# A change to a kernel

A Trainium2 kernel in raw Bass. Each change is traced through the code before it is run; then its result is given, and at the end why.

## The inputs

From the reference program:

~~~python
kernel_name = 'mk_rec_standalone_d1_rec_r8_d56f49'
~~~

The reference program's inputs, by name, type and shape:

~~~text
r_feature_vals: float32 [1024, 39]
r_feature_ids: int32 [1024, 39]
L0_rec_emb: float32 [125000, 16]
L0_rec_bias_emb: float32 [125000, 1]
L0_rec_cin_W0: float32 [200, 1521]
L0_rec_cin_b0: float32 [200]
L0_rec_cin_W1: float32 [200, 3900]
L0_rec_cin_b1: float32 [200]
L0_rec_cin_W2: float32 [200, 3900]
L0_rec_cin_b2: float32 [200]
L0_rec_dnn_W0: float32 [400, 624]
L0_rec_dnn_b0: float32 [400]
L0_rec_dnn_W1: float32 [400, 400]
L0_rec_dnn_b1: float32 [400]
L0_rec_fc_W: float32 [1, 800]
L0_rec_fc_b: float32 [1]
~~~

## The kernel

This version passes the check below. Parts that the changes do not touch are left out, as marked.

~~~python
from contextlib import ExitStack
import concourse.bass as bass
from concourse import mybir
P = 128
BATCH = 1024
FIELDS = 39
DIM = 16
VOCAB = 125000
EMB_COLS = DIM + 1
OUTS = 200
HID = 100
DNN = 400
TILES = BATCH // P
CHUNKS = TILES * DIM
SHIFTS = FIELDS // 2 + 1
PAIRS = SHIFTS * FIELDS
K_LAYER = [PAIRS, HID * FIELDS, HID * FIELDS]
KT = [-(-(k + 1) // P) for k in K_LAYER]
COL0 = [2 * OUTS * sum(KT[:n]) for n in range(3)]
QUARTER = 32
H_QUARTER = HID // 4
Q_COLS = QUARTER * KT[1]
GROUP = 4
# ... lines 24 to 34 left out
H_MAIN = 96
M_MAIN = 31
# ... lines 37 to 39 left out
BLOCK_M = 8
LAST_T = KT[1] - 1
SPARE = 24
L0_ROWS = 3 * FIELDS
L0_SLOTS = KT[0] + 1
# ... lines 45 to 47 left out
PRING, DRING, BANKS = 3, 4, 3
def layer_of(kind, g):
    return g // 2 if kind == "P" else 1 + g // 6
def tiles_of(kind, g):
    if kind == "P":
        return range(GROUP * (g % 2), min(GROUP * (g % 2) + GROUP, KT[0] if g < 2 else KT[1]))
    return range(2 * GROUP + GROUP * (g % 6), min(3 * GROUP + GROUP * (g % 6), KT[1]))
def present(i):
    if not isinstance(i, int):
        return (0, 1, 2)
    return tuple(n for n in range(3) if 0 <= i + 1 - n <= LAST)
def step_order(i):
    return [g for g in ORDER if layer_of(*g) in present(i)]
def p_num(i, k):
    if not isinstance(i, int):
        return i * 6 + k
    first = {-1: 0, 0: 2, CHUNKS - 1: 6 * (CHUNKS - 1) - 2, CHUNKS: 6 * CHUNKS - 6}
    return first.get(i, 6 * i) + k
def d_num(i, d):
    if not isinstance(i, int):
        return i * 12 + (d - 6)
    return d if i == 0 else 12 * i - 6 + d if i < CHUNKS else 12 * CHUNKS - 12 + d
def p_slot(i, k):
    return p_num(i, k) % PRING if isinstance(i, int) else k % PRING
def d_slot(i, d):
# ... lines 73 to 78 stand in the diff
    with ExitStack() as ctx:
        def sb(name, shape, dt):
            return ctx.enter_context(nc.sbuf_tensor(name, shape, dt))
        def sem(name):
            return ctx.enter_context(nc.semaphore(name))
        W = sb("W", [P, 2 * OUTS * sum(KT)], F32R)
        xrep = sb("xrep", [P, 2, KT[1], P], F32)
        l0x = sb("l0x", [P, L0_SLOTS, P], F32)
        prod_p = sb("prod_p", [P, PRING, GROUP * P], F32)
        xhi_p = sb("xhi_p", [P, PRING, GROUP * P], F32R)
        xlo_p = sb("xlo_p", [P, PRING, GROUP * P], F32R)
        xhi_d = sb("xhi_d", [P, DRING, GROUP * P], F32R)
        xlo_d = sb("xlo_d", [P, DRING, GROUP * P], F32R)
        raw = sb("raw", [P, FIELDS * EMB_COLS], F32)
        xin = sb("xin", [P, DIM, XT_COLS], F32)
        xt = sb("xt", [P, DIM, 2, QUARTER], F32)
        val = sb("val", [P, TILES * FIELDS], F32)
        idi = sb("idi", [P, TILES * FIELDS], I32)
        idx = sb("idx", [P, FIELDS], I32)
        fbias = sb("fbias", [P, TILES * FIELDS], F32)
        ident = sb("ident", [P, P], F32)
        fcw = sb("fcw", [P, 2 * OUTS + DNN], F32)
        fcb = sb("fcb", [P, 1], F32)
        hbuf = [sb("hbuf1", [P, P], F32), sb("hbuf2", [P, P], F32)]
        hrep_s = [sb("hrep_s1", [P, P], F32), sb("hrep_s2", [P, P], F32)]
        acc_lo = sb("acc_lo", [P, 3, OUTS], F32)
        spent = sb("spent", [P, OUTS], F32)
        part = sb("part", [P, 3 * CHUNKS], F32)
        dense_part = sb("dense_part", [P, TILES], F32)
# ... lines 108 to 119 stand in the diff
        dx_hi = [W[:, at + s * NK * P:at + (s + 1) * NK * P] for s in range(3)]
        at += 3 * NK * P
        dx_lo = [W[:, at + s * NK * P:at + (s + 1) * NK * P] for s in range(3)]
        assert at + 3 * NK * P <= COL0[2]
        dh_hi = [W[:, s * 4 * P:(s + 1) * 4 * P] for s in range(2)]
        dh_lo = [W[:, (2 + s) * 4 * P:(3 + s) * 4 * P] for s in range(2)]
        assert 16 * P <= COL0[1]
        dense_bias = l0x[:].rearrange("p s n -> p (s n)")[:, 0:2 * DNN]
        even, uneven = [xrep[:, n, :, :].rearrange("p t n -> p (t n)") for n in range(2)]
        dx = [xin[:].rearrange("p d x -> p (d x)")[:, 0:NK * P], xt[:].rearrange("p d j s -> p (d j s)")[:, 0:NK * P]]
        dx += [uneven[:, k * NK * P:(k + 1) * NK * P] for k in range(6)]
        D0_AT, D1_AT = BLOCK_M * P, BLOCK_M * P + NK * DNN
        assert 2 * DNN <= D0_AT and D1_AT <= 3 * BLOCK_M * P and D1_AT + 2 * DNN <= KT[1] * P
        D_PIECES = [(0, 3, D0_AT), (3, NK, D0_AT + 3 * DNN), (NK, NK + 2, 0), (NK + 2, DKT, 3 * BLOCK_M * P)]
        def dense_raw(a, b, at):
            return even[:, at:at + (b - a) * DNN].rearrange("p (k o) -> p k o", o=DNN)
        dense_h = [prod_p[:, s, :] for s in range(2)]
        dense_spent = acc_lo[:].rearrange("p n o -> p (n o)")[:, 0:DNN]
        acc = [ctx.enter_context(nc.psum_tensor(f"acc{n}", [P, 512], F32)) for n in range(3)]
        hrep = [ctx.enter_context(nc.psum_tensor(f"hrep{n + 1}", [P, 4, P], F32)) for n in range(2)]
        prod_d = [ctx.enter_context(nc.psum_tensor(f"prod_d{n}", [P, GROUP * P], F32)) for n in range(BANKS)]
        def dram(name, shape):
            return nc.dram_tensor(name, shape, F32, kind="Internal").ap()
        xs = dram("xs", (CHUNKS, M_ALL, P))
        lin_ab = dram("lin_ab", (KT[0] * P, OUTS))
        lin_ba = dram("lin_ba", (KT[0] * P, OUTS))
        lin = [None, dram("lin1", (HID * FIELDS, OUTS)), dram("lin2", (HID * FIELDS, OUTS))]
        dense_in = x_store.rearrange("a b -> (a b)").rearrange("(k r n) -> k r n", k=TILES, n=P)
        s_small = sem("small_loaded")
        s_fc = sem("fc_loaded")
# ... lines 150 to 158 stand in the diff
        s_xt0 = sem("first_inputs_turned")
        s_x0 = sem("first_inputs_stored")
        s_pairs = sem("first_pairs_laid_out")
        s_pt = sem("first_pairs_turned")
        s_l0c = sem("first_layer0_inputs")
        s_ids = sem("ids_step")
# ... lines 165 to 168 left out
        s_xin = sem("inputs_scaled")
# ... lines 170 to 185 left out
        s_hbuf = [sem("h1_taken"), sem("h2_taken")]
# ... lines 187 to 206 left out
        s_out = sem("output_stored")
        block = ctx.enter_context(nc.Block())
        def weights(layer):
            return W[:, COL0[layer]:COL0[layer] + KT[layer] * 2 * OUTS].rearrange(
                "p (k two o) -> p k two o", two=2, o=OUTS)
# ... lines 212 to 217 stand in the diff
        ODD = KT[1] - 3
# ... lines 219 to 237 stand in the diff
            for q in range(4):
                rows = lin[layer][used * q:used * (q + 1), :]
                engine.dma_start(rows[0:full * QUARTER, :].rearrange("(t s) o -> s t o", s=QUARTER),
                                 src[QUARTER * q:QUARTER * (q + 1), 0:full, :]).then_inc(s_lin[layer], 16)
                engine.dma_start(rows[full * QUARTER:used, :],
                                 src[QUARTER * q:QUARTER * q + used - full * QUARTER, full, :]).then_inc(
                                     s_lin[layer], 16)
        def load_weights(engine, layer, src):
            engine.wait_ge(s_lin[layer], 16 * LIN_DMAS[layer])
            to, rest = raw_weights(layer, 0, ODD), odd[layer]
            rows = lin[layer].rearrange("(h m) o -> h m o", m=FIELDS)
            s = s_w[layer]
            engine.dma_start(to[0:H_MAIN, :, :], rows[0:H_MAIN, 0:ODD, :]).then_inc(s, 16)
            engine.dma_start(rest[0:H_MAIN, 0:2, :], rows[0:H_MAIN, ODD:LAST_T, :]).then_inc(s, 16)
            for e in range(3):
                engine.dma_start(to[H_MAIN:P, BLOCK_M * e:BLOCK_M * (e + 1), :],
                                 rows[QUARTER * e:QUARTER * (e + 1), M_MAIN:FIELDS, :]).then_inc(s, 16)
            for i in range(4):
                engine.dma_start(to[H_MAIN + i:P:4, SPARE:ODD, :],
                                 rows[H_MAIN + i, 0:QUARTER, :].rearrange("(j t) o -> j t o", t=4)).then_inc(s, 16)
            engine.dma_start(rest[H_MAIN:P - 4, 0, :],
                             rows[H_MAIN:HID, QUARTER:FIELDS, :].rearrange("i j o -> j i o")).then_inc(s, 16)
            bias = H_QUARTER * FIELDS
            engine.dma_start(rest[P - 4:P - 3, 0, :],
                             src[bias % QUARTER:bias % QUARTER + 1, bias // QUARTER, :]).then_inc(s, 16)
            engine.dma_start(rest[H_MAIN:P, 1, :], rows[64:H_MAIN, LAST_T, :]).then_inc(s, 16)
            engine.dma_start(rest[:, 2, :],
                             rows[0:64, LAST_T, :].unsqueeze(0).broadcast_to([2, 64, OUTS])).then_inc(s, 16)
        @block.sync
        def _(sp):
            def waited():
# ... lines 269 to 279 stand in the diff
                        sp.dma_start(
                            xs[bass.ds(first + at, count), QUARTER * j:QUARTER * j + n,
                               QUARTER * q:QUARTER * (q + 1)].rearrange("d c b -> c d b"),
                            xt[QUARTER * q:QUARTER * q + n, at:at + count, j, :]).then_inc(done, 16)
            def store_inputs(tile):
# ... lines 285 to 287 left out
            def store_dense_inputs(tile):
                sp.wait_ge(s_xs, tile * 128 + 128)
                waited()
                sp.dma_start(dense_in[bass.ds(tile, 1), :, :].rearrange("k (d m) n -> (k d) m n", m=FIELDS),
                             xs[bass.ds(tile * DIM, DIM), 0:FIELDS, :]).then_inc(s_din, 16)
            def field_rows(c, at, count):
                return xs[bass.ds(c, 1), at:at + count, :].rearrange("c m n -> (c m n)")
            def load_layer0(c):
                for j in range(3):
                    x = field_rows(c, 0, M_ALL)
                    sp.dma_start(l0x[FIELDS * j:FIELDS * (j + 1), 0, :],
                                 bass.AP(tensor=x.tensor, offset=x.offset, ap=[[P, FIELDS], [1, P]])).then_inc(
                                     s_l0x, 16)
                    x = field_rows(c, KT[0] * j, FIELDS)
                    sp.dma_start(l0x[FIELDS * j:FIELDS * (j + 1), 1:L0_SLOTS, :],
                                 bass.AP(tensor=x.tensor, offset=x.offset,
                                         ap=[[P, FIELDS], [P, KT[0]], [1, P]])).then_inc(s_l0x, 16)
            def load_block(c, buf, e):
                n = min(BLOCK_M, M_MAIN - BLOCK_M * e)
                t0 = BLOCK_M * e
                sp.dma_start(xrep[0:H_MAIN, buf, t0:t0 + n, :].rearrange("p t n -> p (t n)"),
                             field_rows(c, t0, n).partition_broadcast(H_MAIN)).then_inc(s_xblk[e], 16)
                if e < 3:
                    sp.dma_start(xrep[H_MAIN:P, buf, t0:t0 + BLOCK_M, :].rearrange("p t n -> p (t n)"),
                                 field_rows(c, M_MAIN, BLOCK_M).partition_broadcast(QUARTER)).then_inc(
                                     s_xblk[e], 16)
                else:
# ... lines 315 to 322 left out
                    sp.dma_start(xrep[H_MAIN:P, buf, SPARE + 5, :],
                                 field_rows(c, LAST_T, 1).partition_broadcast(QUARTER)).then_inc(s_xblk[e], 16)
            def step(i, buf):
# ... lines 326 to 333 left out
                load_block(i + 1, buf, 1)
# ... lines 335 to 337 left out
                load_block(i + 1, buf, 2)
# ... lines 339 to 341 left out
                load_block(i + 1, buf, 0)
                if full:
                    sp.wait_ge(s_prod_d, d_num(i, 11) + 1)
                    waited()
                load_block(i + 1, buf, 3)
# ... lines 347 to 359 stand in the diff
            load_weights(sp, 2, w2)
            sp.wait_ge(s_xt, 1)
            store_rows(0, EARLY, DIM - EARLY, s_xs)
            store_dense_inputs(0)
            step(1, 0)
            with sp.Fori(0, TILES - 1) as k:
                for j in range(DIM):
# ... lines 367 to 370 left out
                    step(k * DIM + (j + 2), (j + 1) % 2)
            for i in range(2 + DIM * (TILES - 1), LAST):
                step(i, (i + 1) % 2)
# ... lines 374 to 376 left out
            def load_dense(tile):
                to = dx[tile].rearrange("p (t n) -> p t n", n=P)
                sp.dma_start(to[:, 0:whole, :],
                             dense_in[tile, 0:whole * P, :].rearrange("(t p) n -> p t n", p=P)).then_inc(s_dx[tile], 16)
                sp.dma_start(to[0:rest, whole, :], dense_in[tile, whole * P:DENSE_K[0], :]).then_inc(s_dx[tile], 16)
# ... lines 382 to 385 left out
            for a, b, at in D_PIECES[0:2]:
                sp.dma_start(dense_raw(a, b, at), d0[:, a:b, :]).then_inc(s_draw[0], 16)
            sp.wait_ge(s_prod_p, p_num(LAST, 5) + 1)
            sp.wait_ge(s_prod_d, d_num(LAST, 11) + 1)
            for a, b, at in D_PIECES[2:4]:
                sp.dma_start(dense_raw(a, b, at), d1[:, a - NK:b - NK, :]).then_inc(s_draw[1], 16)
# ... lines 392 to 399 left out
        def _(pool):
            def waited():
                pool.sem_inc(s_mark, 1)
            def copy_idx(tile, nth):
                nc.gpsimd.tensor_copy(idx[:], idi[:, bass.ds(tile * FIELDS, FIELDS)]).then_inc(s_idx, 1)
                pool.wait_ge(s_idx, nth)
                waited()
            def gather(m):
                nc.gpsimd.indirect_dma_start(
                    out=raw[:, m * EMB_COLS:(m + 1) * EMB_COLS], out_offset=None, in_=table,
                    in_offset=bass.IndirectOffsetOnAxis(ap=idx[:, m:m + 1], axis=0)).then_inc(s_gather, 16)
            def scale(tile, reuse):
# ... lines 412 to 419 left out
                nc.gpsimd.tensor_tensor(xin[:, :, 0:FIELDS], rows[:, 0:DIM, :],
                                        v.unsqueeze(1).broadcast_to([P, DIM, FIELDS]), ALU.mult).then_inc(s_xin, 1)
                nc.gpsimd.tensor_tensor(xin[:, :, FIELDS:M_ALL], rows[:, 0:DIM, 0:more],
                                        v[:, 0:more].unsqueeze(1).broadcast_to([P, DIM, more]),
                                        ALU.mult).then_inc(s_xin, 1)
                nc.gpsimd.tensor_tensor(fbias[:, bass.ds(tile * FIELDS, FIELDS)], rows[:, DIM, :], v,
                                        ALU.mult).then_inc(s_xin, 1)
                pool.wait_ge(s_xin, 3 * tile + 3)
                waited()
            def product(i, par, k):
                n, layer, tiles = p_num(i, k), layer_of("P", k), tiles_of("P", k)
# ... lines 431 to 438 left out
                elif k == 4:
                    l, count = spread_of(i, 2)
                    pool.wait_ge(s_hrep[l], count * 2 - 1)
                if some(n - 2):
                    pool.wait_ge(s_lo_p, n - 2)
                a, count = tiles[0], len(tiles)
                to = prod_p[:, p_slot(i, k), 0:count * P].rearrange("p (t n) -> p t n", n=P)
# ... lines 446 to 451 left out
            def low(i, k):
                n, slot, cols = p_num(i, k), p_slot(i, k), len(tiles_of("P", k)) * P
                pool.wait_ge(s_hi_p, n + 1)
                nc.gpsimd.tensor_tensor(xlo_p[:, slot, 0:cols], prod_p[:, slot, 0:cols],
                                        xhi_p[:, slot, 0:cols].bitcast(F32), ALU.subtract).then_inc(s_lo_p, 1)
            def p_groups(i):
                return [g for kind, g in step_order(i) if kind == "P"]
            def step(i, par, ahead, rows=()):
                mine = p_groups(i)
                for at, k in enumerate(mine):
                    for m in rows[at * len(rows) // len(mine):(at + 1) * len(rows) // len(mine)]:
                        gather(m)
                    if at + 1 < len(mine):
                        product(i, par, mine[at + 1])
                    elif ahead is not None:
# ... lines 467 to 471 left out
            def gathers(j):
                n = (j - FREE_AT - 1) % DIM
                if j != FREE_AT:
                    for m in range(sum(COUNTS[0:n]), sum(COUNTS[0:n + 1])):
                        gather(m)
            nc.gpsimd.memset(ident[:], 0.0).then_inc(s_ident, 1)
            pool.wait_ge(s_ident, 1)
            nc.gpsimd.affine_select(out=ident[:], in_=ident[:], compare_op=ALU.not_equal, fill=1.0, base=0,
                                    pattern=[[-1, P]], channel_multiplier=1).then_inc(s_ident, 1)
# ... lines 481 to 492 stand in the diff
            product(0, 0, 0)
# ... lines 494 to 500 stand in the diff
            low(0, 2)
            for m in range(4, 7):
                gather(m)
            product(1, 1, 0)
            low(0, 3)
            for m in range(7, 9):
                gather(m)
            step(1, 1, 0, range(9, BEFORE))
            with pool.Fori(0, TILES - 1) as k:
                for j in range(DIM):
# ... lines 511 to 514 left out
                    step(k * DIM + (j + 2), j % 2, 0)
            for i in range(2 + DIM * (TILES - 1), CHUNKS):
                step(i, i % 2, p_groups(i + 1)[0])
            step(CHUNKS, 0, None)
            pool.wait_ge(s_lo_p, p_num(CHUNKS, 5) + 1)
            nc.gpsimd.memset(prod_p[:, 0:2, DNN:GROUP * P], 0.0).then_inc(s_dpad, 1)
            def dense_weights_low(n):
                a, b, at = D_PIECES[n]
                pool.wait_ge(s_dwhi, n + 1)
                nc.gpsimd.tensor_tensor(dense_w[:, a:b, 1, :], dense_raw(a, b, at),
                                        dense_w[:, a:b, 0, :].bitcast(F32), ALU.subtract).then_inc(s_dwlo, 1)
            dense_weights_low(0)
            dense_weights_low(1)
            for tile in range(TILES):
# ... lines 529 to 533 left out
                nc.gpsimd.tensor_tensor(dx_lo[s], dx[tile], dx_hi[s].bitcast(F32), ALU.subtract).then_inc(s_dxlo, 1)
        @block.tensor
        def _(pe):
            def split_tile(bank, hi, lo, w, first, last):
                pe.matmul(bank[:, 0:2 * OUTS], hi, w, start=first, stop=last, skip_group_check=True)
                return pe.matmul(bank[:, 0:OUTS], lo, w[:, 0:OUTS], start=False, stop=last, skip_group_check=True)
            def multiply(i, kind, g):
# ... lines 541 to 546 left out
                    pe.wait_ge(s_lo_d, d_num(i, g) + 1)
                    slot, hi_ring, lo_ring, done = d_slot(i, g), xhi_d, xlo_d, s_mm_d
                first, last = (kind, g) in (("P", 0), ("D", 0), ("D", 6)), (kind, g) in (("P", 1), ("P", 3), ("D", 11))
                bank = bank_of(layer, c)
                if first and bank is not acc[layer]:
                    pe.wait_ge(s_hbuf[0], CHUNKS)
# ... lines 553 to 559 stand in the diff
                    start, end = first and n == 0, last and t == tiles[-1]
                    if layer > 0 and t == LAST_T:
                        mm = pe.matmul(bank[:, 0:2 * OUTS], hi, w, start=start, stop=end,
                                       skip_group_check=True)
                    else:
                        mm = split_tile(bank, hi, lo, w, start, end)
                mm.then_inc(done, 1)
            def turn(l, c, i):
                pe.wait_ge(s_hbuf[l], c + 1)
                if not isinstance(c, int) or c > 0:
                    pe.wait_ge(s_prod_d, d_num(i, 5 + 6 * l) + 1)
                pe.transpose(hrep[l][:, 0, :], hbuf[l][:], ident[:]).then_inc(s_turn[l], 1)
            def turn_last():
                pe.wait_ge(s_hbuf[1], CHUNKS)
                pe.wait_ge(s_prod_d, d_num(LAST, 5) + 1)
                pe.transpose(hrep[0][:, 0, :], hbuf[1][:], ident[:]).then_inc(s_turn[0], 1)
            def step(i):
                layers = present(i)
                for kind, g in step_order(i):
                    multiply(i, kind, g)
                    if (kind, g) == ("D", 8) and layers == (1, 2):
                        turn_last()
                    if (kind, g) == ("P", 3) and 2 in layers and 0 in layers:
                        turn(0, i + 1, i)
                    if (kind, g) == ("D", 1) and isinstance(i, int) and i == 1:
                        turn(1, 0, 0)
                    if (kind, g) == ("D", 10) and 1 in layers and 0 in layers:
                        turn(1, i, i)
# ... lines 588 to 594 stand in the diff
            pe.wait_ge(s_pad, 1)
            first_inputs(0, (prod_d[0], prod_d[1]))
            first_inputs(1, (prod_d[2], acc[2]))
            multiply(-1, "P", 0)
            multiply(-1, "P", 1)
# ... lines 600 to 602 left out
            multiply(0, "D", 0)
            multiply(0, "D", 1)
            multiply(0, "P", 2)
            multiply(0, "D", 2)
            multiply(0, "D", 3)
            turn(0, 1, 0)
            multiply(0, "D", 4)
            multiply(0, "D", 5)
            multiply(0, "P", 3)
            step(1)
            with pe.Fori(2, LAST - 1) as i:
                step(i)
            step(LAST - 1)
# ... lines 616 to 667 left out
        def _(act):
            def load_layer0_weights():
                act.wait_ge(s_lin[0], 16 * LIN_DMAS[0])
                act.wait_ge(s_pad, 1)
                for to, src in zip(raw0, (lin_ab, lin_ba)):
                    for j in range(3):
                        n = min(KT[0], SHIFTS - KT[0] * j)
                        act.dma_start(to[FIELDS * j:FIELDS * (j + 1), 0:n, :],
                                      src[KT[0] * FIELDS * j:KT[0] * FIELDS * j + n * FIELDS, :].rearrange(
                                          "(t a) o -> a t o", a=FIELDS)).then_inc(s_w[0], 16)
                act.dma_start(raw0[0][L0_ROWS:L0_ROWS + 1, 0, :], lin_ab[PAIRS:PAIRS + 1, :]).then_inc(s_w[0], 16)
            def split_weights(layer, n):
                a, b = PIECES[layer][n]
                if layer == 0:
                    act.wait_ge(s_wsum, 1)
                else:
                    act.wait_ge(s_w[layer], 16 * W_DMAS[layer])
                nc.scalar.activation(weights(layer)[:, a:b, 0, :], raw_weights(layer, a, b), ACT.Copy).then_inc(s_whi, 1)
            def high(i, kind, g):
                cols = len(tiles_of(kind, g)) * P
                if kind == "P":
# ... lines 689 to 692 left out
                    nc.scalar.activation(xhi_p[:, slot, 0:cols], prod_p[:, slot, 0:cols], ACT.Copy).then_inc(s_hi_p, 1)
                else:
# ... lines 695 to 698 left out
                    nc.scalar.activation(xhi_d[:, slot, 0:cols], prod_d[d_bank(i, g)][:, 0:cols],
                                         ACT.Copy).then_inc(s_hi_d, 1)
            def low_copy(layer, c, i):
# ... lines 702 to 705 left out
                if some(c):
                    act.wait_ge(s_acc[layer], c)
                nc.scalar.activation(acc_lo[:, layer, :], bank_of(layer, c)[:, OUTS:2 * OUTS],
                                     ACT.Copy).then_inc(s_acclo[layer], 1)
            def take(l, c):
# ... lines 711 to 720 stand in the diff
                    act.wait_ge(s_turn[0], CHUNKS + 1)
                    act.wait_ge(s_prod_p, p_num(LAST, 3) + 1)
                else:
                    act.wait_ge(s_turn[l], c + 1)
                    if some(c):
                        act.wait_ge(s_prod_p, p_num(i, 3 + 2 * l) + 1)
                h = hrep[l][:, 0, :]
                nc.scalar.activation(hrep_s[l][0:H_MAIN, :], h[0:H_MAIN, :], ACT.Copy)
                nc.scalar.activation(hrep_s[l][H_MAIN:P, :], h[0:QUARTER, :], ACT.Copy).then_inc(s_hrep[l], 1)
                nc.scalar.activation(hrep[l][0:H_MAIN, 2:4, :],
                                     h[0:H_MAIN, :].unsqueeze(1).broadcast_to([H_MAIN, 2, P]), ACT.Copy)
                nc.scalar.activation(hrep[l][H_MAIN:P, 3, :], h[QUARTER:2 * QUARTER, :], ACT.Copy)
                nc.scalar.activation(hrep[l][H_MAIN:P, 2, :], h[2 * QUARTER:3 * QUARTER, :], ACT.Copy)
# ... lines 734 to 736 left out
            def step(i):
                layers = present(i)
                p_groups = p_groups_of(i)
                for kind, g in step_order(i):
                    if kind == "D":
# ... lines 742 to 766 left out
                    if (kind, g) == ("D", 8) and layers == (1, 2):
                        take(1, i)
                    if (kind, g) == ("D", 9) and layers == (1, 2):
                        spread(1, i, i)
                    if (kind, g) == ("D", 6) and layers == (2,):
                        low_copy(2, i - 2, i - 1)
                    if (kind, g) == ("D", 8) and layers == (2,):
# ... lines 774 to 776 left out
            def dense_weights_high(n):
                a, b, at = D_PIECES[n]
                act.wait_ge(s_draw[n // 2], 32)
                act.wait_ge(s_mm_p, p_num(LAST, 3) + 1)
                nc.scalar.activation(dense_w[:, a:b, 0, :], dense_raw(a, b, at), ACT.Copy).then_inc(s_dwhi, 1)
            def dense_high(tile):
                act.wait_ge(s_dx[tile], 32)
                if tile >= 3:
                    act.wait_ge(s_da, tile - 2)
                nc.scalar.activation(dx_hi[tile % 3], dx[tile], ACT.Copy).then_inc(s_dxhi, 1)
            act.dma_start(lin_ab.rearrange("(t p) o -> p t o", p=P), w0_ab).then_inc(s_lin[0], 16)
# ... lines 788 to 807 stand in the diff
            high(0, "D", 3)
            take(0, 1)
            high(0, "P", 3)
            high(0, "D", 4)
            high(0, "D", 5)
            spread(0, 1, 0)
            high(1, "P", 0)
            step(1)
            with act.Fori(2, LAST - 1) as i:
                step(i)
            step(LAST - 1)
            step(LAST)
            step(CHUNKS)
# ... lines 821 to 827 left out
            for tile in range(TILES):
# ... lines 829 to 831 left out
                nc.scalar.activation(dense_h[tile % 2][:, 0:DNN], acc[1 + tile % 2][:, 0:DNN],
                                     ACT.Relu).then_inc(s_dh, 1)
# ... lines 834 to 838 left out
                nc.scalar.activation(dh_hi[tile % 2], prod_d[tile % 2][:], ACT.Copy).then_inc(s_dhhi, 1)
        @block.vector
        def _(dve):
            def table_rows(cols, to, nth):
                f, n = idf[:, cols], neg[:, cols]
                if nth > 0:
                    dve.wait_ge(s_ids, nth)
                nc.vector.tensor_copy(f, idi[:, cols]).then_inc(s_ids, 1)
                dve.wait_ge(s_ids, nth + 1)
                nc.vector.tensor_scalar(n, f, 0.0, float(VOCAB), ALU.is_lt, ALU.mult).then_inc(s_ids, 1)
                dve.wait_ge(s_ids, nth + 2)
                nc.vector.tensor_tensor(f, f, n, ALU.add).then_inc(s_ids, 1)
                dve.wait_ge(s_ids, nth + 3)
                nc.vector.tensor_scalar(to, f, 0.0, float(VOCAB - 1), ALU.max, ALU.min).then_inc(s_ids, 1)
# ... lines 853 to 870 stand in the diff
                nc.vector.tensor_tensor(xin[:, a:b, 0:FIELDS], rows[:, a:b, :],
                                        v.unsqueeze(1).broadcast_to([P, b - a, FIELDS]), ALU.mult).then_inc(done, 1)
                nc.vector.tensor_tensor(xin[:, a:b, FIELDS:M_ALL], rows[:, a:b, 0:more],
                                        v[:, 0:more].unsqueeze(1).broadcast_to([P, b - a, more]),
                                        ALU.mult).then_inc(done, 1)
            def first_biases():
                rows = raw[:].rearrange("p (m d) -> p d m", d=EMB_COLS)
                nc.vector.tensor_tensor(fbias[:, 0:FIELDS], rows[:, DIM, :], val[:, 0:FIELDS],
                                        ALU.mult).then_inc(s_xin, 1)
            def turn(a, b, done):
                nc.vector.transpose(xt[:, a:b, :, :].rearrange("p d j s -> p (d j) s"),
                                    xin[:, a:b, :].rearrange("p d (j s) -> p (d j) s", s=QUARTER)).then_inc(done, 1)
            def turn_inputs(tile):
                dve.wait_ge(s_xin, tile * 3 + 3)
# ... lines 885 to 891 stand in the diff
                nc.vector.tensor_copy(to[:, 1:L0_SLOTS, :, :], bass.AP(
                    tensor=x.tensor, offset=x.offset,
                    ap=[x.ap[0], [1, KT[0]], [KT[0], 3], [1, FIELDS]])).then_inc(s_pairs, 1)
            def first_layer0(c, banks):
                if c > 0:
                    dve.wait_ge(s_prod_p, 2 * c)
                for n, bank in enumerate(banks):
                    dve.wait_ge(s_pt, 2 * c + n + 1)
                    nc.vector.tensor_copy(l0x[0:L0_ROWS, 4 * n:4 * n + 4, :].rearrange("p s n -> p (s n)"),
                                          bank[0:L0_ROWS, :]).then_inc(s_l0c, 1)
            def split_weights(layer, pieces):
                for n in pieces:
                    a, b = PIECES[layer][n]
                    done = W_DONE[layer] - len(PIECES[layer]) + n + 1
                    dve.wait_ge(s_whi, done)
                    src, hi, lo = raw_weights(layer, a, b), weights(layer)[:, a:b, 0, :], weights(layer)[:, a:b, 1, :]
                    if layer > 0 and a == ODD:
                        nc.vector.tensor_tensor(lo[64:P, 2, :], hi[64:P, 2, :].bitcast(F32),
                                                hi[64:P, 2, :].bitcast(F32), ALU.subtract)
                        nc.vector.tensor_tensor(lo[0:64, 2, :], src[0:64, 2, :], hi[0:64, 2, :].bitcast(F32),
                                                ALU.subtract)
                        src, hi, lo = src[:, 0:2, :], hi[:, 0:2, :], lo[:, 0:2, :]
                    nc.vector.tensor_tensor(lo, src, hi.bitcast(F32), ALU.subtract).then_inc(s_wlo, 1)
            def product(i, par, d):
                n, layer, tiles = d_num(i, d), layer_of("D", d), tiles_of("D", d)
# ... lines 917 to 923 left out
                a, count = tiles[0], len(tiles)
                to = prod_d[d_bank(i, d)][:, 0:count * P].rearrange("p (t n) -> p t n", n=P)
# ... lines 926 to 932 left out
            def low(i, d):
                n, slot, bank = d_num(i, d), d_slot(i, d), prod_d[d_bank(i, d)]
                count = len(tiles_of("D", d))
# ... lines 936 to 943 left out
            def evacuate(layer, c):
# ... lines 945 to 950 left out
                nc.vector.scalar_tensor_tensor(
                    out=spent[:, 0:n], in0=bank[:, o:o + n], scalar=0.0, in1=fcw[:, f:f + n],
                    op0=ALU.max, op1=ALU.mult,
                    accum_out=part[:, bass.ds(c + layer * CHUNKS, 1)]).then_inc(s_dot[layer], 1)
            def d_groups(i):
                return [g for kind, g in step_order(i) if kind == "D"]
            def step(i, par, ahead):
                layers, mine = present(i), d_groups(i)
                for at, d in enumerate(mine):
# ... lines 960 to 964 left out
                    if isinstance(i, int) and i == 1 and d in W2_AT:
                        split_weights(2, [W2_AT[d]])
# ... lines 967 to 978 left out
            dve.wait_ge(s_w[0], 16 * W_DMAS[0])
            nc.vector.tensor_tensor(raw0[0], raw0[0], raw0[1], ALU.add).then_inc(s_wsum, 1)
            split_weights(0, [0])
            dve.wait_ge(s_small, 16)
            dve.wait_ge(s_gather, 16 * FIELDS)
            first_scale(0, EARLY, s_xin0)
            dve.wait_ge(s_xin0, 2)
            lay_out_pairs(0)
# ... lines 987 to 1001 stand in the diff
            low(0, 0)
            split_weights(1, [3])
# ... lines 1004 to 1009 stand in the diff
            product(0, 0, 5)
            low(0, 3)
            low(0, 4)
            low(0, 5)
            product(1, 1, 0)
            product(1, 1, 1)
            step(1, 1, [0, 1])
            with dve.Fori(0, TILES - 1) as k:
                for j in range(DIM):
                    if j == 9:
                        turn_inputs(k + 1)
                    step(k * DIM + (j + 2), j % 2, [0, 1])
            for i in range(2 + DIM * (TILES - 1), CHUNKS):
                step(i, i % 2, d_groups(i + 1)[0:2])
            step(CHUNKS, 0, [])
            evacuate(2, LAST)
            dve.wait_ge(s_dbias, 32)
            def dense_first_sum(tile):
                bank = acc[1 + tile % 2][:, 0:DNN]
                dve.wait_ge(s_da, tile + 1)
                nc.vector.tensor_tensor(bank, bank, dense_bias[:, 0:DNN], ALU.add).then_inc(s_dasum, 1)
            def dense_hidden_low(tile):
                dve.wait_ge(s_dhhi, tile + 1)
                nc.vector.tensor_tensor(dh_lo[tile % 2], prod_d[tile % 2][:], dh_hi[tile % 2].bitcast(F32),
                                        ALU.subtract).then_inc(s_dhlo, 1)
# ... lines 1035 to 1051 left out
            dve.wait_ge(s_xin, 3 * TILES)
# ... lines 1053 to 1068 left out
def kernel(**inputs):
# ... lines 1070 to 1108 left out
    args = [nc.dram_tensor(n, v.shape, mybir.dt.from_np(v.dtype), kind="ExternalInput").ap()
            for n, v in arrays.items()]
    args.append(nc.dram_tensor("scores", (BATCH,), F32, kind="ExternalOutput").ap())
# ... lines 1112 to 1115 left out
~~~

## The check

Each version is built for the chip and then run in the instruction-level simulator with its race detector on. The run must end, and the outputs must be finite and agree with the reference within bounds. A version can fail by a data race, a semaphore race, a deadlock, NaN or inf, wrong values, a read of memory that it has not written, or a refusal by the build. The simulator fills memory that was never written with NaN and refuses most reads of bytes that still belong to an earlier tile.

## Change 1, to the kernel above

~~~diff
--- before.py
+++ after.py
@@ -73,6 +73,26 @@
     return d_num(i, d) % DRING if isinstance(i, int) else (d + 2) % DRING
 def d_bank(i, d):
     return d_num(i, d) % BANKS if isinstance(i, int) else d % BANKS
+def w1_runs():
+    runs = []
+    for k in range(24):
+        e, g = k // 8, k % 8
+        at = {}
+        for m in range(FIELDS):
+            if m < M_MAIN - 1:
+                at[m] = (QUARTER * e + g, m)
+            elif m >= M_MAIN:
+                at[m] = (H_MAIN + g, BLOCK_M * e + m - M_MAIN)
+            else:
+                at[m] = (QUARTER * e + g, LAST_T) if e < 2 else (H_MAIN + g, LAST_T - 1)
+        for m in range(FIELDS):
+            r = k * FIELDS + m
+            if runs and r % QUARTER and runs[-1][4] == k and at[m] == (runs[-1][2], runs[-1][3] + runs[-1][1]):
+                runs[-1][1] += 1
+            else:
+                runs.append([r, 1, *at[m], k])
+    return [tuple(r[0:4]) for r in runs]
+W1_RUNS = w1_runs()
 def some(n):
     return not isinstance(n, int) or n > 0
 def rec_kernel(nc, x_store, vals, ids, table, w0_ab, w0_ba, w1, w2, d0, d0_b, d1, d1_b, fc_w, fc_b, out):
@@ -108,12 +128,18 @@
         sums = sb("sums", [P, 4 * TILES], F32)
         total = sb("total", [P, 3 * TILES], F32)
         score = sb("score", [P, TILES], F32)
-        odd = [None, sb("odd1", [P, 3, OUTS], F32), sb("odd2", [P, 3, OUTS], F32)]
+        odd = [None, None, sb("odd2", [P, 3, OUTS], F32)]
         idf = prod_p[:, 0, 0:TILES * FIELDS]
         neg = prod_p[:, 1, 0:TILES * FIELDS]
         both = xrep[:].rearrange("p b t n -> p (b t n)")
-        raw0 = [both[:, n * KT[0] * OUTS:(n + 1) * KT[0] * OUTS].rearrange("p (k o) -> p k o", o=OUTS)
-                for n in range(2)]
+        raw1 = both[:, 0:KT[1] * OUTS].rearrange("p (k o) -> p k o", o=OUTS)
+        at = KT[1] * OUTS
+        assert at + KT[0] * OUTS <= 2 * KT[1] * P
+        raw0 = [prod_p[:].rearrange("p s n -> p (s n)")[:, 0:KT[0] * OUTS], both[:, at:at + KT[0] * OUTS]]
+        raw0 = [r.rearrange("p (k o) -> p k o", o=OUTS) for r in raw0]
+        pairs = [both[:, at:at + L0_SLOTS * L0_ROWS],
+                 prod_p[:].rearrange("p s n -> p (s n)")[:, GROUP * P:GROUP * P + L0_SLOTS * L0_ROWS]]
+        pairs = [x.rearrange("p (s r) -> p s r", r=L0_ROWS) for x in pairs]
         dense_w = W[:, COL0[1]:COL0[1] + DKT * 2 * DNN].rearrange("p (k two o) -> p k two o", two=2, o=DNN)
         NK = len(ROWS[FIRST])
         at = COL0[1] + DKT * 2 * DNN
@@ -150,9 +176,11 @@
         s_lin = [sem(f"weights_in_rows{n}") for n in range(3)]
         s_w = [sem(f"weights_loaded{n}") for n in range(3)]
         s_pad = sem("pads_set")
+        s_ones = sem("ones_set")
         s_wsum = sem("w0_summed")
         s_whi = sem("weights_high")
         s_wlo = sem("weights_low")
+        s_wlo1 = sem("second_piece_of_w1_low")
         s_ident = sem("ident_set")
         s_ids_in = sem("ids_loaded")
         s_xin0 = sem("first_inputs_scaled")
@@ -212,6 +240,8 @@
         def raw_weights(layer, a, b):
             if layer == 0:
                 return raw0[0][:, a:b, :]
+            if layer == 1:
+                return raw1[:, a:b, :]
             if a >= ODD:
                 return odd[layer][:, a - ODD:b - ODD, :]
             return weights(layer)[:, a:b, 1, :].bitcast(F32)
@@ -219,19 +249,42 @@
         BLOCK_SEM = [32, 32, 32, 64]
         PIECES = [[(0, KT[0])]] + 2 * [[(8, 16), (0, 8), (16, 24), (24, ODD), (ODD, KT[1])]]
         W_DONE = [1, 6, 11]
-        LIN_DMAS = [2, 8, 8]
-        W_DMAS = [7, 13, 13]
+        LIN_DMAS = [2, None, 8]
+        W_DMAS = [7, len(W1_RUNS) + 26, 13]
         def bank_of(layer, c):
             return acc[0] if layer == 2 and isinstance(c, int) and c == LAST else acc[layer]
         def spread_of(i, layer):
             return (0, CHUNKS + 1) if isinstance(i, int) and i == CHUNKS else (layer - 1, i + 2 - layer)
         W2_AT = {4: 0, 5: 1, 6: 2, 7: 3, 8: 4}
-        W_NEEDED = [{("P", 0): 1},
-                    {("D", 0): 2, ("P", 2): 3, ("D", 2): 4, ("D", 4): 5, ("D", 5): 6},
-                    {("D", 6): 7, ("P", 4): 8, ("D", 8): 9, ("D", 10): 10, ("D", 11): 11}]
-        def pairs(c):
-            return xrep[:, 1, :, :].rearrange("p t n -> p (t n)")[
-                :, c * L0_SLOTS * L0_ROWS:(c + 1) * L0_SLOTS * L0_ROWS].rearrange("p (s r) -> p s r", r=L0_ROWS)
+        W_NEEDED = [{("P", 0): (s_wlo, 1)},
+                    {("D", 0): (s_wlo, 2), ("P", 2): (s_wlo1, 1), ("D", 2): (s_wlo, 3), ("D", 4): (s_wlo, 4),
+                     ("D", 5): (s_wlo, 5)},
+                    {("D", 6): (s_wlo, 6), ("P", 4): (s_wlo, 7), ("D", 8): (s_wlo, 8), ("D", 10): (s_wlo, 9),
+                     ("D", 11): (s_wlo, 10)}]
+        def load_weights1(engine):
+            row, step = KT[1] * OUTS, QUARTER * KT[1] * OUTS
+            offset = w1[0:1, 0:1, :].offset
+            def rows_at(first, ap):
+                return bass.AP(tensor=w1.tensor, offset=offset + first % QUARTER * row + first // QUARTER * OUTS,
+                               ap=ap + [[1, OUTS]])
+            def load(to, src):
+                engine.dma_start(to, src).then_inc(s_w[1], 16)
+            for first, count, part, tile in W1_RUNS:
+                to = raw1[part:part // QUARTER * QUARTER + QUARTER:8, tile:tile + count, :]
+                load(to.rearrange("p k o -> p (k o)"), rows_at(first, [[step, 4], [row, count]]))
+            last = 24 * FIELDS
+            for t in range(4):
+                for j, count in ((0, 6), (6, 2)):
+                    load(raw1[H_MAIN + 4 * j:H_MAIN + 4 * (j + count), SPARE + t, :],
+                         rows_at(last + 4 * j + t, [[4 * row, count], [step, 4]]))
+            engine.wait_ge(s_pad, 1)
+            load(raw1[H_MAIN:P - 4, SPARE + 4, :], rows_at(last + QUARTER, [[row, 7], [step, 4]]))
+            load(raw1[P - 4:P - 3, SPARE + 4, :], rows_at(25 * FIELDS, [[row, 1]]))
+            for e in range(2):
+                for g in range(8):
+                    part = 64 + QUARTER * e + g
+                    load(raw1[part:part // QUARTER * QUARTER + QUARTER:8, LAST_T, :],
+                         rows_at((8 * e + g) * FIELDS + M_MAIN - 1, [[step, 4]]))
         def rows_of_weights(engine, layer, src):
             used = H_QUARTER * FIELDS
             full = used // QUARTER
@@ -269,11 +322,9 @@
                 sp.sem_inc(s_mark_sp, 1)
             sp.dma_start(idi[:], ids.rearrange("(p t) m -> p (t m)", p=P)).then_inc(s_ids_in, 16)
             sp.dma_start(val[:], vals.rearrange("(p t) m -> p (t m)", p=P)).then_inc(s_small, 16)
-            rows_of_weights(sp, 1, w1)
+            load_weights1(sp)
             sp.dma_start(fcw[:], fc_w.partition_broadcast(P)).then_inc(s_fc, 16)
             sp.dma_start(fcb[:], fc_b.partition_broadcast(P)).then_inc(s_fc, 16)
-            sp.wait_ge(s_pad, 1)
-            load_weights(sp, 1, w1)
             def store_rows(first, at, count, done):
                 for q in range(4):
                     for j, n in ((0, QUARTER), (1, M_ALL - QUARTER)):
@@ -347,13 +398,13 @@
             sp.wait_ge(s_xt0, 1)
             store_rows(0, 0, EARLY, s_x0)
             sp.wait_ge(s_x0, 128)
-            sp.wait_ge(s_wlo, W_DONE[0])
+            sp.wait_ge(s_ones, 1)
             for e in (1, 2, 0, 3):
                 load_block(0, 0, e)
             rows_of_weights(sp, 2, w2)
-            sp.wait_ge(s_pt, 4)
             sp.wait_ge(s_prod_p, p_num(0, 1) + 1)
             load_layer0(2)
+            sp.wait_ge(s_ones, 2)
             for e in (1, 2, 0, 3):
                 sp.wait_ge(s_xblk[e], BLOCK_SEM[e])
                 load_block(1, 1, e)
@@ -481,12 +532,15 @@
             pool.wait_ge(s_ids, 4)
             for m in range(FIELDS):
                 gather(m)
+            a, b = PIECES[1][1]
+            pool.wait_ge(s_whi, 3)
+            nc.gpsimd.tensor_tensor(weights(1)[:, a:b, 1, :], raw_weights(1, a, b),
+                                    weights(1)[:, a:b, 0, :].bitcast(F32), ALU.subtract).then_inc(s_wlo1, 1)
             pool.wait_ge(s_ids, 8)
             pool.wait_ge(s_gather, 16 * FIELDS)
             copy_idx(1, 1)
-            pool.wait_ge(s_xin, 3)
-            gather(0)
             product(-1, 1, 0)
+            pool.wait_ge(s_pt, 4)
             product(-1, 1, 1)
             low(-1, 0)
             low(-1, 1)
@@ -494,7 +548,8 @@
             product(0, 0, 1)
             low(0, 0)
             low(0, 1)
-            for m in range(1, 4):
+            pool.wait_ge(s_xin, 3)
+            for m in range(4):
                 gather(m)
             product(0, 0, 2)
             product(0, 0, 3)
@@ -553,7 +608,7 @@
                 elif first and some(c):
                     pe.wait_ge((s_hbuf[0], s_hbuf[1], s_dot[2])[layer], c)
                 if isinstance(i, int) and c == 0 and (kind, g) in W_NEEDED[layer]:
-                    pe.wait_ge(s_wlo, W_NEEDED[layer][(kind, g)])
+                    pe.wait_ge(*W_NEEDED[layer][(kind, g)])
                 for n, t in enumerate(tiles):
                     w = W[:, COL0[layer] + t * 2 * OUTS:COL0[layer] + (t + 1) * 2 * OUTS]
                     hi, lo = hi_ring[:, slot, n * P:(n + 1) * P], lo_ring[:, slot, n * P:(n + 1) * P]
@@ -588,7 +643,7 @@
             def first_inputs(c, banks):
                 pe.wait_ge(s_pairs, 2 * c + 2)
                 for n in range(L0_SLOTS):
-                    t = pe.transpose(banks[n // 4][0:L0_ROWS, n % 4 * P:(n % 4 + 1) * P], pairs(c)[:, n, :], ident[:])
+                    t = pe.transpose(banks[n // 4][0:L0_ROWS, n % 4 * P:(n % 4 + 1) * P], pairs[c][:, n, :], ident[:])
                     if n % 4 == 3:
                         t.then_inc(s_pt, 1)
             pe.wait_ge(s_ident, 2)
@@ -711,10 +766,17 @@
                 act.wait_ge(s_dot[l], c + 1)
                 if some(c):
                     act.wait_ge(s_turn[l], c)
-                nc.scalar.activation(hbuf[l][:, 0:H_MAIN], acc[l][:, 0:H_MAIN], ACT.Relu)
+                h = acc[l][:, 0:HID]
+                if l == 0:
+                    by_q = h.rearrange("p (q k) -> p q k", q=4)
+                    nc.scalar.activation(hbuf[l][:, 0:H_MAIN].rearrange("p (e q g) -> p e q g", e=3, q=4),
+                                         by_q[:, :, 0:24].rearrange("p q (e g) -> p e q g", e=3), ACT.Relu)
+                    last = by_q[:, :, 24]
+                else:
+                    nc.scalar.activation(hbuf[l][:, 0:H_MAIN], h[:, 0:H_MAIN], ACT.Relu)
+                    last = h[:, H_MAIN:HID]
                 nc.scalar.activation(hbuf[l][:, H_MAIN:P].rearrange("p (j i) -> p j i", i=4),
-                                     acc[l][:, H_MAIN:HID].unsqueeze(1).broadcast_to([P, 8, 4]),
-                                     ACT.Relu).then_inc(s_hbuf[l], 1)
+                                     last.unsqueeze(1).broadcast_to([P, 8, 4]), ACT.Relu).then_inc(s_hbuf[l], 1)
             def spread(l, c, i):
                 if l == 1 and isinstance(c, int) and c == LAST:
                     l = 0
@@ -788,20 +850,17 @@
             act.dma_start(lin_ba.rearrange("(t p) o -> p t o", p=P), w0_ba).then_inc(s_lin[0], 16)
             load_layer0_weights()
             split_weights(0, 0)
+            for n in range(len(PIECES[1])):
+                split_weights(1, n)
             high(-1, "P", 0)
             high(-1, "P", 1)
             high(0, "P", 0)
-            split_weights(1, 0)
-            split_weights(1, 1)
             low_copy(0, 0, -1)
             take(0, 0)
             spread(0, 0, -1)
             high(0, "P", 1)
-            split_weights(1, 2)
             high(0, "D", 0)
-            split_weights(1, 3)
             high(0, "D", 1)
-            split_weights(1, 4)
             high(0, "P", 2)
             low_copy(0, 1, 0)
             high(0, "D", 2)
@@ -853,18 +912,19 @@
             dve.wait_ge(s_ids_in, 16)
             table_rows(slice(0, FIELDS), idx[:], 0)
             table_rows(slice(0, TILES * FIELDS), idi[:], 4)
+            dve.wait_ge(s_ids, 8)
+            nc.vector.memset(raw1[H_MAIN:P, SPARE + 4:SPARE + 5, :], 0.0)
             for n in range(2):
                 nc.vector.memset(raw0[n], 0.0)
-            for layer in (1, 2):
-                nc.vector.memset(odd[layer][H_MAIN:P, 0, :], 0.0)
-            for buf in range(2):
-                for t in (SPARE + 4, LAST_T):
-                    nc.vector.memset(xrep[H_MAIN:P, buf, t, :], 1.0)
-            assert 2 * KT[0] * OUTS <= (SPARE + 4) * P
+            nc.vector.memset(odd[2][H_MAIN:P, 0, :], 0.0)
             for l in range(2):
                 nc.vector.memset(hrep[l][H_MAIN:P, 1, :], 1.0)
             nc.vector.memset(l0x[H_MAIN:P, :, :], 1.0)
             nc.vector.memset(xin[:, :, M_ALL:XT_COLS], 0.0).then_inc(s_pad, 1)
+            def set_ones(buf):
+                for t in (SPARE + 4, LAST_T):
+                    op = nc.vector.memset(xrep[H_MAIN:P, buf, t, :], 1.0)
+                op.then_inc(s_ones, 1)
             def first_scale(a, b, done):
                 rows = raw[:].rearrange("p (m d) -> p d m", d=EMB_COLS)
                 v, more = val[:, 0:FIELDS], M_ALL - FIELDS
@@ -885,7 +945,7 @@
                 dve.wait_ge(s_xs, tile * 128)
                 turn(0, DIM, s_xt)
             def lay_out_pairs(c):
-                to = pairs(c).rearrange("p s (j a) -> p s j a", a=FIELDS)
+                to = pairs[c].rearrange("p s (j a) -> p s j a", a=FIELDS)
                 x = xin[:, c, 0:M_ALL]
                 nc.vector.tensor_copy(to[:, 0, :, :], x[:, 0:FIELDS].unsqueeze(1).broadcast_to(
                     [P, 3, FIELDS])).then_inc(s_pairs, 1)
@@ -987,15 +1047,16 @@
             turn(0, EARLY, s_xt0)
             lay_out_pairs(1)
             first_layer0(0, (prod_d[0], prod_d[1]))
+            split_weights(1, [0, 2])
+            dve.wait_ge(s_wlo1, 1)
+            set_ones(0)
+            first_layer0(1, (prod_d[2], acc[2]))
             first_scale(EARLY, DIM, s_xin)
             first_biases()
             dve.wait_ge(s_xin, 3)
             turn(EARLY, DIM, s_xt)
-            first_layer0(1, (prod_d[2], acc[2]))
-            split_weights(1, [0, 1])
             dve.wait_ge(s_fc, 32)
             evacuate(0, 0)
-            split_weights(1, [2])
             product(0, 0, 0)
             product(0, 0, 1)
             product(0, 0, 2)
@@ -1004,6 +1065,7 @@
             product(0, 0, 3)
             low(0, 1)
             split_weights(1, [4])
+            set_ones(1)
             product(0, 0, 4)
             low(0, 2)
             evacuate(0, 1)
~~~

### Trace

1. The hunks, in order.
- `w1_runs`: new list of DMA runs from `w1` into `raw1`.
- Buffers: `odd1` dropped. `raw1` is `both[:, 0:6200]`. `raw0[0]` moves to `prod_p`, `raw0[1]` to `both[:, 6200:7600]`. `pairs[0]` sits at `both[:, 6200:]`, `pairs[1]` at `prod_p` column 512.
- New semaphores `s_ones`, `s_wlo1`.
- `raw_weights(1, ...)` returns `raw1`.
- `W_DMAS[1]`, `W_NEEDED` renumbered, new `load_weights1`.
- SP: `load_weights1` replaces two calls, and the `s_pad` wait moves inside it.
- SP: `s_ones` waits replace `s_wlo` and `s_pt` waits.
- Pool: computes low of piece (0, 8), waits `s_pt` 4, `gather(0)` moves later.
- PE: unpacked weight wait, `pairs[c]`.
- ACT `take`: permuted h for l == 0. All five `split_weights(1, n)` run first.
- DVE: memsets changed, `set_ones`, splits reordered.

2. Sizes. PAIRS = 20·39 = 780, KT[0] = 7, KT[1] = 31, L0_SLOTS = 8, L0_ROWS = 117. `both` has 7936 columns, so the assert 7600 ≤ 7936 holds. `prod_p` has 1536 columns: `raw0[0]` takes 0:1400, `pairs[1]` takes 512:1448. `pairs[0]` takes 6200:7136. SBUF shrinks by `odd1`. Pool's new operands `raw1` and `W` are SBUF, and the Pool function `low` already writes an F32R tile in this form.

3. The `s_wlo` count. `split_weights` on the DVE ends every piece with `.then_inc(s_wlo, 1)`. Layer 0 gives 1. `split_weights(1, [0, 2])` gives 2 and 3, `[3]` gives 4, `[4]` gives 5, layer 2 gives 6 to 10. Piece 1 goes to `s_wlo1`. `W_NEEDED` matches: D0 covers tiles 8:12 at 2, D2 covers 16:20 at 3, D4 at 4, D5 at 5, layer 2 at 6 to 10. `W_DONE = [1, 6, 11]` now serves `s_whi`, whose order is 1, then 2 to 6, so `pool.wait_ge(s_whi, 3)` is piece 1. The counts agree. Any other use of `s_wlo` lies in lines left out.

4. The `s_w[1]` count. After the runs come 4·2 + 1 + 1 + 2·8 = 26 DMAs, equal to `len(W1_RUNS) + 26`. ACT waits for the full total, so no partial value is used.

5. Does `raw1` get the right rows? `rows_of_weights` shows source partition 32q + r % 32, tile r // 32, with r = k·39 + m. `rows_at` steps `step` for q and `row` for r, and `r % QUARTER` breaks a run at the tile edge. For k = 0: destination partitions 0, 8, 16, 24. For k = 9 (e = 1, g = 1): 33, 41, 49, 57. `take` writes column 32e + 8q + g from `by_q[:, q, 8e + g]`, the same map. For k = 24: `last` = 936, 936 % 32 = 8, so j = 0..5 reaches row 8 + 20 + 3 = 31 and j = 6 starts the next tile. Destination order 4j + q matches "p (j i)". `last + QUARTER` = 968 gives rows 8 to 14, and the bias at 975 matches `H_QUARTER * FIELDS`. Tile 30 on 64:128 repeats 0:64, with a = ODD = 28 handling `lo[64:P, 2]`. Coverage of partitions 96:128: tiles 0:24 from m ≥ 31, 24:28, 28 (125:128 by memset), 29 from e = 2, 30 from the duplicates. Nothing stays unwritten.

6. Memset against loads. `raw1[H_MAIN:P, 28:29]` is zeroed on the DVE, and the loads into tile 28 there follow `engine.wait_ge(s_pad, 1)`. The runs before that wait touch tile 28 only on partitions below 96. `raw0[0]` overlaps `idf` and `neg`, and `dve.wait_ge(s_ids, 8)` precedes its memset. ACT's loads of `raw0` wait on `s_pad`.

7. `pairs[0]` over `raw0[1]`. The last read is the add with `.then_inc(s_wsum, 1)`. ACT waits on `s_wsum`, the DVE then waits `s_whi` 1 before `lay_out_pairs(0)`. Ordered by that chain.

8. `pairs[1]` over `raw0[0]`. ACT's read is covered by `s_whi` 1. The DVE's own subtract reads it in `split_weights(0, [0])`. `first_scale` and `dve.wait_ge(s_xin0, 2)` stand between that read and the write. The Trainium skill, "PSUM — Partial Sum Buffer", states that the VectorE queue is strict FIFO, so the wait on the later instructions closes it.

9. Pool products into `prod_p`. `product(-1, 1, 0)` writes slot 0, columns 0:512, clear of `pairs[1]`. It reads `l0x` filled by `first_layer0(0)`, which follows the `raw0[0]` read on the DVE. Its wait is left out. `product(-1, 1, 1)` writes slot 1 behind the new `pool.wait_ge(s_pt, 4)`, and slot 2 follows. Is a cycle formed? `s_pt` 4 needs `s_pairs` 4, given by `lay_out_pairs(1)` before any wait on Pool products. No cycle there. `set_ones(0)` needs `s_wlo1`, which Pool gives before its products.

10. `load_block(0, 0, e)` over `raw1`. Buffer 0 is columns 0:3968, that is `raw1` tiles 0 to 19, pieces 0, 1 and 2. The DVE reads pieces 0 and 2, Pool reads piece 1 behind `dve.wait_ge(s_wlo1, 1)`, and SP waits `s_ones` 1. ACT's reads are covered by `s_whi` 4. The question left is the DVE against itself: `set_ones(0)` writes columns 3584:3712 and 3840:3968, `raw1` tiles 17 to 19, and the preceding DVE instruction is the subtract of piece (16, 24), which reads them. The only wait between is on Pool's `s_wlo1`, not `s_wlo` 3. This is a write after a read on one FIFO engine. The Trainium skill, "VectorE: DVE Perf Modes", measures a stale read after a write without a semaphore; of a write overtaking an earlier read on that engine the Trainium skill does not say. The memset is queued behind the read in order, which is the ordering the lines give.

11. `load_block(1, 1, e)`. Buffer 1 is columns 3968:7936: `raw1` tiles 19 to 30, `raw0[1]`, `pairs[0]`. `set_ones(1)` follows `split_weights(1, [4])` on the DVE, and SP waits `s_ones` 2. Its columns 7552:7680 and 7808:7936 miss `raw1` and `pairs[0]`. The removed `sp.wait_ge(s_pt, 4)` is replaced twice over: `first_layer0(1)` waits `s_pt` 4 before `set_ones(1)`. Is chunk 1 needed before `set_ones(1)`? Only products D0 to D3 of step 0 and the lows of D0 and D1 precede it, all on buffer 0.

12. Moved gathers. `gather(0..3)` overwrite `raw` behind `pool.wait_ge(s_xin, 3)`. The DVE gives 3 after `first_layer0(1)`, which needs `s_prod_p` 2, given earlier by Pool. `copy_idx(1, 1)` still waits for the 39 gathers.

13. Weighing. Counts, layout and cross-engine overwrites close on printed lines, except that the wait of `product(-1, 1, 0)` in step 9 is left out. The riskiest new access is the overwrite of `raw1` in buffer 0 by `set_ones(0)` and `load_block(0, 0, e)`, closed by `dve.wait_ge(s_wlo1, 1)`, the DVE's FIFO order and `sp.wait_ge(s_ones, 1)`. The same-engine write after read of step 10 is the possible race, not a certain one. The forecast is a pass.

Verdict before the run: it passes the check (chance of passing: 62 in 100).

### Result

The version failed with a data race.

~~~text
RaceCondition: Single-core race (core 0)
WRITE(xrep) without proper synchronization with prior op READ(xrep) which is DVE instruction #29, but this WRITE is only synchronized with DVE instructions through #22.
Prior Instruction I-5526 : DVE TensorTensor wait:S[weights_high]>=4 out=[dt.float32r@W_set+9400:[[27600, 128], [400, 8], [1, 200]]] in=[dt.float32@xrep_set+3200:[[7936, 128], [1, 1600]], dt.float32@W_set+9200:[[27600, 128], [400, 8], [1, 200]]] op=AluOpType.subtract  update:S[weights_low]++1
Current Instruction I-5528 : DVE Memset wait:S[second_piece_of_w1_low]>=1 out=[dt.float32@xrep_set+765440:[[7936, 32], [1, 128]]] mode=Const constant=1065353216 
~~~

## Trying a fix

Step 10 found this pair. I-5526 reads `xrep` from column 3200 for 1600; I-5528 writes 3584:3712 on partitions 96:128, since 765440 = 96·7936 + 3584. DVE sync reaches #22, not #29. The repair tried waits for that read's own increment, `s_wlo` 3; no other printed overwrite shares the slip.

~~~diff
--- before.py
+++ after.py
@@ -1049,4 +1049,5 @@
             first_layer0(0, (prod_d[0], prod_d[1]))
             split_weights(1, [0, 2])
+            dve.wait_ge(s_wlo, 3)
             dve.wait_ge(s_wlo1, 1)
             set_ones(0)
~~~

Layer 0 and pieces 0 and 2 bring `s_wlo` to exactly 3 before the wait, so it cannot block, and it covers both memsets of `set_ones(0)`. `set_ones(1)` meets `raw0[1]` only at 7552:7600, whose reads were ordered through `s_wsum` and `s_whi` 1. No space or count changes. The left risk is a later fault that this one hid, in left-out waits of the products or in the `w1` layout. Chance of passing: 80 in 100.

The patched version passed the check.

The run confirms that a wait for `s_wlo` 3 orders both memsets of `set_ones(0)` behind the read, and that no second fault was hidden; the patched version was not run on a chip. The patch cures the fault with a completion wait on the reading subtract. It gives up only the DVE's freedom to start these memsets before that subtract ends. No part of the change is lost.

## Why change 1 failed

The rule comes from the message: a DVE write must be synchronized with an earlier DVE read of the same bytes, and queue order does not count. In the passing kernel the memsets stood before `s_pad`, where no DVE read of `xrep` preceded them, and the assert kept them off `raw0`.

Harm on a chip is doubtful (not run). The model in the Trainium skill, "VectorE: DVE Perf Modes", holds an instruction whose output starts in another quadrant than the last output there until every earlier Vector instruction has finished, and the memset starts at partition 96 after an output from partition 0.

The trace in hindsight. Step 10 noted "The only wait between is on Pool's `s_wlo1`, not `s_wlo` 3", then closed the pair with "The memset is queued behind the read in order, which is the ordering the lines give." It took queue order for completion, and step 13 repeated that while still calling the pair the possible race. The printed code showed the gap: the subtract carries `.then_inc(s_wlo, 1)`, and nothing before the memset waits on it.

Step 10's columns and tiles are right. Step 8 stands because `dve.wait_ge(s_xin0, 2)` is a completion wait on later DVE instructions, although the step also leans on the FIFO. Step 11 rests on a wait of the same kind, SP's wait for `s_ones` 2, and the patched version passes with it.

To carry over. When a change aliases a staging buffer onto memory that the same engine later overwrites in raw Bass, look before the write for a wait on an increment that follows the read's completion, such as the one on the reading instruction itself. On the DVE, queue order does not satisfy the race detector, nor does a wait on another engine's semaphore whose increment does not itself follow the read.
